# A change to a kernel

A Trainium2 kernel in raw Bass. Each change is traced through the code before it is run; then its result is given, and at the end why.

## The inputs

From the reference program:

~~~python
kernel_name = 'mk_decoder_postln_d1_seqx_r4_aee5e3'
~~~

The reference program's inputs, by name, type and shape:

~~~text
x: float32 [8, 256, 256]
ctx_1024: float32 [8, 256, 256]
L0_attn_A_log: float32 [256, 16]
L0_attn_W_B: float32 [16, 256]
L0_attn_W_C: float32 [256, 16]
L0_attn_D_skip: float32 [256]
L0_attn_log_dt: float32 [256]
L0_attn_W_in: float32 [512, 256]
L0_attn_b_in: float32 [512]
L0_attn_W_out: float32 [256, 256]
L0_attn_b_out: float32 [256]
L0_attn_ln_g: float32 [256]
L0_attn_ln_b: float32 [256]
L0_xattn_igate_w: float32 [8, 768]
L0_xattn_igate_b: float32 [8]
L0_xattn_fgate_w: float32 [8, 768]
L0_xattn_fgate_b: float32 [8]
L0_xattn_norm_w: float32 [256]
L0_ffn_gate_w: float32 [6, 256]
L0_ffn_gate_b: float32 [6]
L0_ffn_ew1: float32 [6, 256, 256]
L0_ffn_ew2: float32 [6, 256, 256]
L0_ffn_ew3: float32 [6, 256, 256]
L0_ffn_fc1: float32 [256, 256]
L0_ffn_fc2: float32 [256, 256]
L0_ffn_fc3: float32 [256, 256]
~~~

## The kernel

This version passes the check below. Parts that the changes do not touch are left out, as marked.

~~~python
import math
import concourse.bass as bass
from concourse import mybir
F32 = mybir.dt.float32
F32R = mybir.dt.float32r
BF16 = mybir.dt.bfloat16
I32 = mybir.dt.int32
ALU = mybir.AluOpType
ACT = mybir.ActivationFunctionType
X = mybir.AxisListType.X
P = 128
B, S, D = 8, 256, 256
T = B * S // P
KC = D // P
NG = 4
GT = T // NG
GN = GT * P
NS = 16
NH, DH = 8, 32
HG = P // DH
DV = DH + 1
NE = 6
EPS = 1e-5
LOG_FLOOR = -math.log(1e-8)
QK_SCALE = DH ** -0.5
MASKED = -1e30
C_LOGDT, C_DSKIP, C_BIN, C_LNG, C_LNB, C_ALOG, C_GB = 0, 2, 4, 8, 10, 12, 44
N_COLS = 46
def build(nc, x, ctx, ctx_t, cols, rows, win_t, wb_t, wc_t, wout_t, gates_t, moe_w, router_t, out):
    class Region:
        def __init__(self, start):
            self.at = start
        def __call__(self, name, shape, dt=F32):
            size = int(np_prod(shape[1:])) * (2 if dt == BF16 else 4)
            t = nc.alloc_sbuf_tensor_at(name, shape, dt, offset=self.at)
            self.at += (size + 31) // 32 * 32
            return t
    def np_prod(xs):
        n = 1
        for v in xs:
            n *= v
        return n
# ... lines 43 to 46 left out
    acc = keep("acc", [P, T, D])
# ... lines 48 to 61 left out
    col = keep("col", [P, N_COLS])
    row = keep("row", [P, 2 * D + NE])
    b_half = row[:, 0:D]
    b_out_row, norm_w_row, gate_b_row = row[:, 0:D], row[:, D:2 * D], row[:, 2 * D:]
    wb = keep("wb", [P, KC, NS])
    wc = keep("wc", [3 * NS, D])
    wc3 = keep("wc3", [3 * NS, D], F32R)
    gw = keep("gw", [P, 3 * KC, 2 * NH])
    gw_ctx = keep("gw_ctx", [P, KC, 2 * NH])
    stats = keep("stats", [P, T, 6])
    mv = keep("mv", [P, T, 2])
    rstd = keep("rstd", [P, T])
    shift = keep("shift", [P, T])
    small = keep("small", [P, T, 2 * NH])
    tok = keep("tok", [P, 4, B * NH])
    wr = keep("wr", [P, KC, NE])
    wrh = keep("wrh", [P, KC, NE], F32R)
    wrl = keep("wrl", [P, KC, NE], F32R)
    raw = keep("raw", [P, 3, KC, D])
    expert0_at = keep.at
    wh0 = keep("wh0", [P, 3, KC, D], F32R)
    wl0 = keep("wl0", [P, 3, KC, D], F32R)
    shared_at = keep.at
    ra = Region(shared_at)
    decay_pow = ra("decay_pow", [P, NS, KC, P])
    rt = Region(shared_at)
    toep = rt("toep", [P, NS, S])
    yset_at = rt.at
    rt.at += 3 * 4 * KC * GN
    ra = Region(max(ra.at, rt.at))
    xm_t = ra("xm_t", [3 * NS, B * S], F32R)
    cx_t = ra("cx_t", [P, KC, B * S])
    win = ra("win", [P, KC, 2 * D])
    ra_top = ra.at
    rw_ = Region(expert0_at)
    wih = rw_("wih", [P, KC, 2 * D], F32R)
    wil = rw_("wil", [P, KC, 2 * D], F32R)
    rs = Region(ra_top)
# ... lines 100 to 187 left out
    ps = nc.alloc_psum_tensor("ps", [P, 8, 512], F32)
    apad = nc.dram_tensor("apad", [NS, 3 * P], F32).ap()
    gd = nc.dram_tensor("gd", [2, B, NH, S], F32).ap()
    md = nc.dram_tensor("md", [2, B, NH, NH, S], F32).ap()
    names = {}
    def sem(name):
        assert name not in names
        names[name] = nc.alloc_semaphore(name)
        return names[name]
    def wait(eng, s, n):
        if not isinstance(n, int) or n > 0:
            eng.wait_ge(s, n)
    s_col, s_row, s_win, s_wb, s_wc, s_wout, s_gw, s_wr, s_cxt = (
        sem(f"loaded_{n}") for n in ("col", "row", "win", "wb", "wc", "wout", "gw", "wr", "cxt"))
# ... lines 202 to 218 left out
    s_dtm, s_bias, s_bin2, s_winf, s_wih, s_wil, s_woh, s_wol, s_gwc = (
        sem(n) for n in ("dt_mean_copied", "bias_summed", "bias_made", "win_scaled", "win_hi", "win_lo", "wout_hi",
                         "wout_lo", "gate_ctx_weights"))
# ... lines 222 to 249 left out
    s_fst, s_fag, s_fve, s_frs, s_fout, s_store = (
        sem(n) for n in ("stats_out", "aggr_out", "vareps_out", "rstd_out", "out_made", "out_stored"))
    U = 4 * (NE + 1)
    def tile_ps(bank, k):
        return ps[:, bank, k * P:(k + 1) * P]
    def gate_ps(t):
        return ps[:, 6, t * 2 * NH:(t + 1) * 2 * NH]
    block_cm = nc.Block()
    with block_cm as block:
        @block.sync
        def _(sp):
            xv = x.rearrange("(t p) d -> p t d", p=P)
            sp.dma_start(col[:], cols).then_inc(s_col, 16)
            sp.dma_start(x_tm[:, 0:GT, :], xv[:, 0:GT, :]).then_inc(s_x[0], 16)
            sp.dma_start(win[:], win_t.rearrange("(c p) n -> p c n", p=P)).then_inc(s_win, 16)
            for n in range(1, NG):
                sp.dma_start(x_tm[:, n * GT:(n + 1) * GT, :], xv[:, n * GT:(n + 1) * GT, :]).then_inc(s_x[n], 16)
            sp.dma_start(wb[:], wb_t.rearrange("(c p) n -> p c n", p=P)).then_inc(s_wb, 16)
            sp.dma_start(row[:], rows.partition_broadcast(P)).then_inc(s_row, 16)
            for k in range(3):
                sp.dma_start(wc[k * NS:(k + 1) * NS, :], wc_t).then_inc(s_wc, 16)
            sp.dma_start(wout[:], wout_t.rearrange("(c p) n -> p c n", p=P)).then_inc(s_wout, 16)
            sp.dma_start(gw[:], gates_t.rearrange("(c p) n -> p c n", p=P)).then_inc(s_gw, 16)
            sp.dma_start(cx_t[:], ctx_t.rearrange("(c p) n -> p c n", p=P)).then_inc(s_cxt, 16)
            sp.dma_start(wr[:], router_t.rearrange("(c p) n -> p c n", p=P)).then_inc(s_wr, 16)
            sp.wait_ge(s_const, 1)
            sp.dma_start(apad[:, 0:P], zpad[:]).then_inc(s_pad, 16)
            sp.wait_ge(s_amt_sb, 1)
            sp.dma_start(bass.AP(apad.tensor, P, [[P, 2], [3 * P, NS], [1, P]]), amean_t[:]).then_inc(s_pad, 16)
            sp.wait_ge(s_pad, 32)
            sp.dma_start(toep[:], bass.AP(apad.tensor, 1, [[1, P], [3 * P, NS], [1, S]])).then_inc(s_toep, 16)
            sp.dma_start(raw[:], moe_w[0].rearrange("m (c p) n -> p m c n", p=P)).then_inc(s_raw, 16)
            cxv = ctx_t.rearrange("(c h p) n -> p c h n", h=HG, p=DH)
            ctv = ctx.rearrange("(t p) d -> p t d", p=P)
            def load_k(i, b):
                for h in range(HG):
                    sp.dma_start(kbd[i][h * DH:(h + 1) * DH, :, h, :], cxv[:, :, h, bass.ds(b * S, S)])\
                        .then_inc(s_in[i], 16)
            def load_ctx_q(i, b):
                sp.dma_start(ctb[i][:], ctv[:, bass.ds(b * 2, 2), :]).then_inc(s_in[i], 16)
                sp.dma_start(qb[i][:], xq_t[:, :, bass.ds(b * S, S)]).then_inc(s_in[i], 16)
            def load_gates(i, b):
                sp.dma_start(decl[i][0:2 * NH, :].bitcast(F32),
                             bass.AP(gd.tensor, b * (NH * S), [[B * NH * S, 2], [S, NH], [1, S]])).then_inc(s_in[i], 16)
                sp.dma_start(decr[i][2 * NH:, :, :].rearrange("p h n -> p (h n)").bitcast(F32),
                             bass.AP(md.tensor, b * (NH * NH * S),
                                     [[B * NH * NH * S, 2], [NH * S, NH], [1, NH * S]])).then_inc(s_in[i], 16)
            sp.wait_ge(s_kz, 2)
            sp.dma_start(md.rearrange("a b h k n -> (a b h k n)").rearrange("(p n) -> p n", p=P),
                         kbd[0][:].rearrange("p c h n -> p (c h n)")).then_inc(s_zero, 16)
# ... lines 300 to 327 left out
            for e in range(1, NE + 1):
                sp.wait_ge(s_wl, 3 * e)
                sp.dma_start(raw[:], moe_w[e].rearrange("m (c p) n -> p m c n", p=P)).then_inc(s_raw, 16)
            ov = out.rearrange("(t p) d -> p t d", p=P)
            for lo_, hi_ in ((0, GT), (GT, 2 * GT), (2 * GT, 3 * GT), (3 * GT, T - 2), (T - 2, T)):
                sp.wait_ge(s_fout, hi_)
                sp.dma_start(ov[:, lo_:hi_, :], acc[:, lo_:hi_, :]).then_inc(s_store, 16)
            sp.wait_ge(s_store, 16 * (NG + 1))
        @block.gpsimd
        def _(pool):
# ... lines 338 to 350 left out
            def rsqrt(eps_sem, n, lo, hi, src, done):
                pool.wait_ge(eps_sem, n)
                gp.tensor_tensor(src[:, lo:hi], src[:, lo:hi], pow_e[:, 0:hi - lo], ALU.pow).then_inc(done, 1)
# ... lines 354 to 362 left out
            pool.wait_ge(s_woh, 1)
            gp.tensor_tensor(wol[:], wout[:], woh[:].bitcast(F32), ALU.subtract).then_inc(s_wol, 1)
            gp.memset(mask_b[:], 0.0).then_inc(s_const, 1)
            gp.memset(ident_b[:], 0.0).then_inc(s_const, 1)
# ... lines 367 to 393 left out
            def root_and_shift(n):
                rsqrt(s_ve1, n + 1, n * GT, (n + 1) * GT, rstd, s_rs1)
                pool.wait_ge(s_rs1, n + 1)
                gs = slice(n * GT, (n + 1) * GT)
                pool.wait_ge(s_neg, n + 1)
                gp.tensor_tensor(shift[:, gs], shift[:, gs], rstd[:, gs], ALU.mult).then_inc(s_shift, 1)
# ... lines 400 to 418 left out
            def values(b, i):
                pool.wait_ge(s_vm, b + 1)
                gp.tensor_tensor(vb[i][:, :, :, 0:DH],
                                 ctb[i][:, :, :].rearrange("p c (h d) -> p c h d", h=NH),
                                 vmean[:, :, :].unsqueeze(3).broadcast_to([P, 2, NH, DH]),
                                 ALU.subtract).then_inc(s_vb, 1)
                pool.wait_ge(s_vb, b + 1)
                wait(pool, s_st, b)
                gp.tensor_tensor(wv[:], vb[i][:, 0, :, :],
                                 tok[:, 3, bass.ds(b * NH, NH)].unsqueeze(2).broadcast_to([P, NH, DV]),
                                 ALU.mult).then_inc(s_wv, 1)
            def head_root(b):
                pool.wait_ge(s_var_step, b * 3 + 3)
                gp.tensor_tensor(rsd[:].rearrange("p a h -> p (a h)"), var[:].rearrange("p a h -> p (a h)"),
                                 pow_e[:, 0:2 * NH], ALU.pow).then_inc(s_rsd, 1)
            def residual(b):
                pool.wait_ge(s_hn, b + 1)
                hnv = hn[:].rearrange("p a h d -> p a (h d)")
                gp.tensor_tensor(hnv, hnv, norm_w_row.unsqueeze(1).broadcast_to([P, 2, D]), ALU.mult)\
                    .then_inc(s_hw, 1)
                pool.wait_ge(s_hw, b + 1)
                gp.tensor_tensor(x_tm[:, bass.ds(b * 2, 2), :], hnv, x1[:, bass.ds(b * 2, 2), :],
                                 ALU.add).then_inc(s_r2, 1)
            def norm2_root(b, i):
                pool.wait_ge(lns[1]["vareps"], b + 1)
                gp.tensor_tensor(rstd[:, 2 * i:2 * i + 2], rstd[:, 2 * i:2 * i + 2], pow_e[:, 0:2], ALU.pow)\
                    .then_inc(lns[1]["rstd"], 1)
            values(0, 0)
            values(1, 1)
            def pool_step(b, i):
                if not isinstance(b, int) or b >= 3:
                    norm2_root(b - 3, 1 - i)
                if not isinstance(b, int) or b >= 2:
                    residual(b - 2)
                if not isinstance(b, int) or b < B - 1:
                    values(b + 1, 1 - i)
                head_root(b - 1)
# ... lines 456 to 465 left out
            for u in range(U):
                e, n = divmod(u, 4)
                for f in range(KC):
# ... lines 469 to 472 left out
                    gp.tensor_tensor(hl[u % 2][:, f, :], hbuf[:, f, :], hh[u % 2][:, f, :].bitcast(F32),
                                     ALU.subtract).then_inc(s_hl, 1)
                if u == 0:
                    residual(B - 1)
# ... lines 477 to 485 left out
        def _(act):
            sc = nc.scalar
            act.wait_ge(s_col, 16)
            sc.activation(dt[:], col[:, C_LOGDT:C_LOGDT + KC], ACT.Exp).then_inc(s_edt, 1)
            act.wait_ge(s_decay_step, 1)
            sc.activation(log_a[:], log_a[:], ACT.Exp).then_inc(s_ea, 1)
            act.wait_ge(s_decay_step, 4)
            sc.activation(half_pow[:, :, :, 1], log_a[:], ACT.Exp, scale=float(P)).then_inc(s_p128, 1)
            def powers(q):
                act.wait_ge(s_dmul, q + 1)
                v = decay_pow[:, 4 * q:4 * q + 4, :, :]
                sc.activation(v, v, ACT.Exp).then_inc(s_dexp, 1)
            def hi_parts(ln, n, first_bank, after=None):
                for c in range(KC):
                    act.wait_ge(ln["turned"], KC * n + c + 1)
                    sc.activation(xh[:, c, n * GN:(n + 1) * GN], ps[:, first_bank + c, :], ACT.Copy)\
                        .then_inc(ln["hi"], 1)
            def x_proj(n):
                for j in range(KC):
                    act.wait_ge(s_proj, KC * n + j + 1)
                    act.wait_ge(s_bin2, 1)
                    sc.activation(xq_t[:, j, n * GN:(n + 1) * GN], ps[:, 2 + j, :], ACT.Identity,
                                  bias=b_in2[:, j:j + 1]).then_inc(s_projc, 1)
            def gate_z(n, c):
                act.wait_ge(s_zp, KC * n + c + 1)
                sc.activation(z_t[:, c, n * GN:(n + 1) * GN], ps[:, 4 + c, :], ACT.Silu,
                              bias=b_in2[:, KC + c:KC + c + 1]).then_inc(s_zc, 1)
            powers(0)
            powers(1)
            act.wait_ge(s_winf, KC)
            sc.activation(wih[:], win[:], ACT.Copy).then_inc(s_wih, 1)
            act.wait_ge(s_bias, 1)
            sc.activation(dt_mean[:], ps[:, 7, 32:33], ACT.Copy).then_inc(s_dtm, 1)
            hi_parts(lns[0], 0, 0)
            powers(2)
            hi_parts(lns[0], 1, 4)
            powers(3)
            x_proj(0)
            hi_parts(lns[0], 2, 0)
            act.wait_ge(s_amean, 1)
            sc.activation(amean[:], ps[:, 7, 0:2 * NS], ACT.Copy).then_inc(s_am_sb, 1)
            x_proj(1)
            act.wait_ge(s_am_t, 1)
            sc.activation(amean_t[:], ps[0:2 * NS, 7, 64:64 + P], ACT.Copy).then_inc(s_amt_sb, 1)
            hi_parts(lns[0], 3, 4)
            x_proj(2)
            x_proj(3)
            gate_z(0, 0)
            gate_z(0, 1)
            act.wait_ge(s_mir, 1)
            sc.activation(bmir[:].rearrange("p c s b -> p (c s b)"), ps[:, 0, 0:2 * NS * B], ACT.Copy)\
                .then_inc(s_mirc, 1)
            gate_z(1, 0)
# ... lines 539 to 541 left out
            act.wait_ge(s_conv, 1)
            sc.activation(xmh[:].rearrange("p c s b -> p (c s b)"), ps[:, 1, 0:2 * NS * B], ACT.Copy).then_inc(s_xm, 1)
            act.wait_ge(s_xm, 1)
            for k in (0, 2):
                sc.activation(xm3[:, :, k, :, :].rearrange("p c s b -> p c (s b)"),
                              xmh[:].bitcast(F32).rearrange("p c s b -> p c (s b)"), ACT.Copy).then_inc(s_xm, 1)
            gate_z(3, 0)
            gate_z(3, 1)
            for n in range(NG):
                act.wait_ge(s_xmt, n + 1)
                sc.activation(xm_t[:, n * GN:(n + 1) * GN], ps[0:3 * NS, n, :], ACT.Copy).then_inc(s_xmtc, 1)
            for n in range(NG + 2):
                if n < NG:
                    for c in range(KC):
                        act.wait_ge(s_y, KC * n + c + 1)
                        wait(act, s_o, 2 * (n - 1))
                        sc.activation(yh[n % 2][:, c, :], ybuf[n % 2][:, c, :], ACT.Copy).then_inc(s_yh, 1)
                if n >= 2:
                    act.wait_ge(s_shift, n - 1)
# ... lines 561 to 563 left out
                    for c in range(KC):
                        act.wait_ge(s_x1t, KC * (n - 2) + c + 1)
                        sc.activation(xq_t[:, c, (n - 2) * GN:(n - 1) * GN], ps[:, c, :], ACT.Copy).then_inc(s_q, 1)
            sc.activation(fa[0:1, 0:1], ident[0:1, 0:1], ACT.Exp).then_inc(s_fa, 1)
            act.wait_ge(s_g, NG)
            sc.activation(small[:].rearrange("p t g -> p (t g)"), ps[:, 6, 0:T * 2 * NH], ACT.Copy)\
                .then_inc(s_gc, 1)
            act.wait_ge(s_gt, 1)
            sc.activation(fa[:], ps[:, 7, S:2 * S], ACT.Abs, bias=col[:, C_GB + 1:C_GB + 2]).then_inc(s_fa, 1)
            act.wait_ge(s_fa, 2)
            sc.activation(fe[:], fa[:], ACT.Exp, scale=-1.0).then_inc(s_fe, 1)
# ... lines 575 to 582 left out
            def act_step(b, i, first=False):
                def decay(gi):
                    g_ = b * 4 + gi
                    act.wait_ge(s_sc, g_ + 1)
                    wait(act, s_c, g_ - 1)
                    sc.activation(dec[:, gi % 2, :, :].rearrange("p h s -> p (h s)"), ps[:, gi % 2, :],
                                  ACT.Exp).then_inc(s_dec, 1)
# ... lines 590 to 597 left out
                sc.activation(nm[i][:, 0, :, :].rearrange("p h d -> p (h d)"), ps[:, 4, 0:NH * DV],
                              ACT.Copy).then_inc(s_n0, 1)
            def square(b, i):
                act.wait_ge(s_n0, b + 1)
                act.wait_ge(s_n1, b + 1)
                sc.activation(sq[:], nm[i][:, :, :, 0:DH], ACT.Square).then_inc(s_sq, 1)
# ... lines 604 to 613 left out
            def silu(u):
                for f in range(KC):
                    act.wait_ge(s_ab, KC * u + f + 1)
                    wait(act, s_h, KC * (u - 1) + f + 1)
                    sc.activation(sil[:, f, :], ps[:, 2 * f, :], ACT.Silu).then_inc(s_sil, 1)
                    act.wait_ge(s_h, KC * u + f + 1)
                    wait(act, s_yr, 2 * (u - 1))
                    sc.activation(hh[u % 2][:, f, :], hbuf[:, f, :], ACT.Copy).then_inc(s_hh, 1)
            silu(0)
            hi_parts(lns[1], 2, 6)
# ... lines 624 to 636 left out
        def _(dve):
            v = nc.vector
            def moments(n, src, sems, negate=False, tiles=None):
                st, ag, ve, rs_ = sems
                lo_, hi_ = tiles or (n * GT, (n + 1) * GT)
                for t in range(lo_, hi_):
                    v.bn_stats(stats[:, t, :], src[:, t, :]).then_inc(st, 1)
                for t in range(lo_, hi_):
                    dve.wait_ge(st, t + 1)
                    v.bn_aggr(mv[:, t, :], stats[:, t, :]).then_inc(ag, 1)
                dve.wait_ge(ag, hi_)
                if negate:
                    v.tensor_scalar(shift[:, lo_:hi_], mv[:, lo_:hi_, 0], -1.0, None, ALU.mult).then_inc(s_neg, 1)
                v.tensor_scalar(rstd[:, lo_:hi_], mv[:, lo_:hi_, 1], EPS, None, ALU.add).then_inc(ve, 1)
            def normalise(n, src, sems, done_norm, dst, tiles=None):
                lo_, hi_ = tiles or (n * GT, (n + 1) * GT)
                dve.wait_ge(sems[3], n + 1)
                for t in range(lo_, hi_):
                    v.tensor_scalar(dst(t), src[:, t, :], mv[:, t, 0:1], rstd[:, t:t + 1],
                                    ALU.subtract, ALU.mult).then_inc(done_norm, 1)
            def stats_of(n, src, sems, done_norm, dst):
                moments(n, src, sems)
                normalise(n, src, sems, done_norm, dst)
            v.memset(inv_d[:], 1.0 / D).then_inc(s_inv, 1)
            dve.wait_ge(s_col, 16)
            v.tensor_scalar(log_a[:], col[:, C_ALOG:C_ALOG + KC * NS].rearrange("p (c s) -> p c s", c=KC),
                            80.0, None, ALU.min).then_inc(s_decay_step, 1)
            dve.wait_ge(s_edt, 1)
            v.tensor_scalar(dt[:], dt[:], 1e-4, 1.0, ALU.max, ALU.min).then_inc(s_decay_step, 1)
# ... lines 666 to 674 left out
            v.memset(half_pow[:, :, :, 0], 1.0 / D).then_inc(s_inv, 1)
            def exponents(q):
                dims = [P, 4, KC, P]
                v.tensor_tensor(decay_pow[:, 4 * q:4 * q + 4, :, :],
                                tsteps[:].unsqueeze(1).unsqueeze(1).broadcast_to(dims),
                                log_a[:, :, 4 * q:4 * q + 4].rearrange("p c s -> p s c").unsqueeze(3)
                                .broadcast_to(dims), ALU.mult).then_inc(s_dmul, 1)
            def lo_parts(ln, n, first_bank):
                for c in range(KC):
                    dve.wait_ge(ln["hi"], KC * n + c + 1)
                    v.tensor_tensor(xl[:, c, n * GN:(n + 1) * GN], ps[:, first_bank + c, :],
                                    xh[:, c, n * GN:(n + 1) * GN].bitcast(F32), ALU.subtract)\
                        .then_inc(ln["lo"], 1)
            ln = lns[0]
            ln1_sems = (ln["stats"], ln["aggr"], ln["vareps"], ln["rstd"])
            def moments1(n):
                dve.wait_ge(s_x[n], 16)
                moments(n, x_tm, ln1_sems)
            def normalise1(n):
                normalise(n, x_tm, ln1_sems, ln["normed"], lambda t: x1[:, t, :])
            exponents(0)
            moments1(0)
            exponents(1)
            normalise1(0)
            dve.wait_ge(s_p128, 1)
            v.tensor_scalar(half_pow[:, :, :, 1], half_pow[:, :, :, 1], 1.0 / D, None, ALU.mult)\
                .then_inc(s_decay_step, 1)
            dve.wait_ge(s_win, 16)
            dve.wait_ge(s_bias, 1)
            v.tensor_tensor(b_in2[:], ps[:, 7, 200:204], col[:, C_BIN:C_BIN + 4], ALU.add).then_inc(s_bin2, 1)
            for c in range(KC):
                v.tensor_scalar(win[:, c, :], win[:, c, :], col[:, C_LNG + c:C_LNG + c + 1], None, ALU.mult)\
                    .then_inc(s_winf, 1)
            moments1(1)
            dve.wait_ge(s_wih, 1)
            v.tensor_tensor(wil[:], win[:], wih[:].bitcast(F32), ALU.subtract).then_inc(s_wil, 1)
            exponents(2)
            lo_parts(ln, 0, 0)
            normalise1(1)
            exponents(3)
            moments1(2)
            lo_parts(ln, 1, 4)
            normalise1(2)
            moments1(3)
            normalise1(3)
            lo_parts(ln, 2, 0)
            dve.wait_ge(s_row, 16)
            v.tensor_scalar(b_half, b_out_row, 0.5, None, ALU.mult).then_inc(s_bhalf, 1)
            lo_parts(ln, 3, 4)
            dve.wait_ge(s_wc, 3 * 16)
            v.tensor_copy(wc3[:], wc[:]).then_inc(s_wc3, 1)
            dve.wait_ge(s_wc3, 1)
            lo = slice(2 * NS, 3 * NS)
            v.tensor_tensor(wc3[lo, :], wc[lo, :], wc3[lo, :].bitcast(F32), ALU.subtract).then_inc(s_wc3, 1)
            dve.wait_ge(s_bp, NG)
            dve.wait_ge(s_dtm, 1)
            v.tensor_scalar(bproj[:].rearrange("p c s b -> p (c s b)"), ps[:, 7, 2 * NS * B:4 * NS * B], dt_mean[:, 0:1],
                            None, ALU.mult).then_inc(s_bps, 1)
            dve.wait_ge(s_xm, 1)
            v.tensor_tensor(xm3[:, :, 1, :, :].rearrange("p c s b -> p c (s b)"),
                            ps[:, 1, 0:2 * NS * B].rearrange("p (c n) -> p c n", c=2),
                            xmh[:].bitcast(F32).rearrange("p c s b -> p c (s b)"), ALU.subtract).then_inc(s_xm3, 1)
            dve.wait_ge(s_zp, KC * NG)
            dve.wait_ge(s_zc, KC * NG)
# ... lines 739 to 771 left out
            dve.wait_ge(s_fl, 1)
            v.tensor_tensor(ls[:], fm[:], fl[:], ALU.subtract).then_inc(s_row_step, 1)
            dve.wait_ge(s_row_step, 2)
            v.tensor_tensor_scan(fcum[:], ones[:], ls[:], 0.0, ALU.mult, ALU.add).then_inc(s_row_step, 1)
# ... lines 776 to 780 left out
            H = B * NH
            v.tensor_copy(gm[:, 0, :], g[:]).then_inc(s_gh, 1)
            dve.wait_ge(s_row_step, 5)
            v.tensor_scalar(nmx[:], mx[:], -1.0, None, ALU.mult).then_inc(s_row_step, 1)
            dve.wait_ge(s_gh, 1)
            v.tensor_tensor(gm[H:, 0, :], g[H:, :], gm[H:, 0, :].bitcast(F32), ALU.subtract).then_inc(s_gl, 1)
            dve.wait_ge(s_row_step, 6)
            v.tensor_copy(gm[:, 1, :], nmx[:]).then_inc(s_gh, 1)
            v.tensor_scalar(nr127[:], mx[:, P - 1:P], -1.0, None, ALU.mult).then_inc(s_row_step, 1)
            dve.wait_ge(s_gh, 2)
            v.tensor_tensor(gm[H:, 1, :], nmx[H:, :], gm[H:, 1, :].bitcast(F32), ALU.subtract).then_inc(s_gl, 1)
            v.tensor_tensor(mld[:], fcum[:], mx[:], ALU.add).then_inc(s_row_step, 1)
            dve.wait_ge(s_tt, 1)
            v.tensor_copy(tok[:, 0:3, :].rearrange("p k r -> p (k r)"), ps[:, 6, 0:3 * H]).then_inc(s_tok, 1)
            v.tensor_scalar(tok[:, 3, :], ps[:, 6, 3 * H:4 * H], QK_SCALE, None, ALU.mult).then_inc(s_tok, 1)
            def head_means(b, i):
                dve.wait_ge(s_in[i], (b + (2 - i)) * (B * 8) if not isinstance(b, int) else 128 * (b // 2 + 1))
                wait(dve, s_vm, b)
                v.tensor_reduce(vsum[:], ctb[i][:].rearrange("p c (h d) -> p c h d", h=NH), X, ALU.add)\
                    .then_inc(s_vs, 1)
                dve.wait_ge(s_vs, b + 1)
                wait(dve, s_vb, b)
                v.tensor_scalar(vmean[:], vsum[:], 1.0 / DH, None, ALU.mult).then_inc(s_vm, 1)
            def decayed(b, gi):
                g_ = b * 4 + gi
                dve.wait_ge(s_dec, g_ + 1)
                wait(dve, s_num, g_ - 3)
                v.scalar_tensor_tensor(cmat[:, gi, :, :].rearrange("p h s -> p (h s)"),
                                       ps[:, 2 + gi % 2, :], QK_SCALE,
                                       dec[:, gi % 2, :, :].rearrange("p h s -> p (h s)"),
                                       ALU.mult, ALU.mult).then_inc(s_c, 1)
            def mask_state(b):
                dve.wait_ge(s_st, b + 1)
                wait(dve, s_int, b)
                v.tensor_tensor(state[:].rearrange("p c h d -> p c (h d)"),
                                ps[:, 7, 0:2 * HG * DV].rearrange("p (c n) -> p c n", c=KC),
                                block_mask[:].rearrange("p h d -> p (h d)").unsqueeze(1)
                                .broadcast_to([P, KC, HG * DV]), ALU.mult).then_inc(s_sbd, 1)
            def carried(b):
                dve.wait_ge(s_int, b + 1)
                v.tensor_tensor(carry[:], ps[:, 6, 0:NH * DV].rearrange("p (h d) -> p h d", h=NH),
                                tok[:, 2, bass.ds(b * NH, NH)].unsqueeze(2).broadcast_to([P, NH, DV]),
                                ALU.mult).then_inc(s_car, 1)
            def normaliser(b, i):
                dve.wait_ge(s_car, b + 1)
                dve.wait_ge(s_num, b * 4 + 4)
                v.tensor_tensor(nm[i][:, 1, :, :].rearrange("p h d -> p (h d)"), ps[:, 5, 0:NH * DV],
                                carry[:].rearrange("p h d -> p (h d)"), ALU.add).then_inc(s_n1, 1)
                dve.wait_ge(s_n1, b + 1)
                dve.wait_ge(s_n0, b + 1)
                v.tensor_tensor(nrm[:], nm[i][:, :, :, DH], tok[:, 0:2, bass.ds(b * NH, NH)], ALU.max)\
                    .then_inc(s_norm_step, 1)
                dve.wait_ge(s_norm_step, b * 5 + 1)
                v.scalar_tensor_tensor(nrm[:], nm[i][:, :, :, DH], -1.0, nrm[:], ALU.mult, ALU.max)\
                    .then_inc(s_norm_step, 1)
                dve.wait_ge(s_norm_step, b * 5 + 2)
                v.tensor_scalar(nrm[:], nrm[:], 1e-6, None, ALU.add).then_inc(s_norm_step, 1)
                dve.wait_ge(s_norm_step, b * 5 + 3)
                v.reciprocal(rec[:], nrm[:]).then_inc(s_norm_step, 1)
                dve.wait_ge(s_norm_step, b * 5 + 4)
                v.tensor_tensor(rec2[:], rec[:], rec[:], ALU.mult).then_inc(s_norm_step, 1)
            def variance(b):
                dve.wait_ge(s_sq, b + 1)
                v.tensor_reduce(ssum[:], sq[:], X, ALU.add).then_inc(s_var_step, 1)
                dve.wait_ge(s_var_step, b * 3 + 1)
                dve.wait_ge(s_norm_step, b * 5 + 5)
                v.tensor_tensor(ssum[:], ssum[:], rec2[:], ALU.mult).then_inc(s_var_step, 1)
                dve.wait_ge(s_var_step, b * 3 + 2)
                v.tensor_scalar(var[:], ssum[:], 1.0 / DH, EPS, ALU.mult, ALU.add).then_inc(s_var_step, 1)
            def head_norm(b, i):
                dve.wait_ge(s_rsd, b + 1)
                v.tensor_tensor(rr[:], rsd[:], rec[:], ALU.mult).then_inc(s_rr, 1)
                dve.wait_ge(s_rr, b + 1)
                v.tensor_tensor(hn[:], nm[i][:, :, :, 0:DH], rr[:].unsqueeze(3).broadcast_to([P, 2, NH, DH]),
                                ALU.mult).then_inc(s_hn, 1)
            ln = lns[1]
            def stats2(b, i):
                for k in range(2):
                    v.bn_stats(stats[:, 2 * i + k, :], x_tm[:, bass.ds(b * 2 + k, 1), :]
                               .rearrange("p t d -> p (t d)")).then_inc(ln["stats"], 1)
            def moments2(b, i):
                for k in range(2):
                    v.bn_aggr(mv[:, 2 * i + k, :], stats[:, 2 * i + k, :]).then_inc(ln["aggr"], 1)
                dve.wait_ge(ln["aggr"], b * 2 + 2)
                v.tensor_scalar(rstd[:, 2 * i:2 * i + 2], mv[:, 2 * i:2 * i + 2, 1], EPS, None, ALU.add)\
                    .then_inc(ln["vareps"], 1)
            def normalise2(b, i):
                dve.wait_ge(ln["rstd"], b + 1)
                for k in range(2):
                    v.tensor_scalar(acc[:, bass.ds(b * 2 + k, 1), :].rearrange("p t d -> p (t d)"),
                                    x_tm[:, bass.ds(b * 2 + k, 1), :].rearrange("p t d -> p (t d)"),
                                    mv[:, 2 * i + k, 0:1], rstd[:, 2 * i + k:2 * i + k + 1],
                                    ALU.subtract, ALU.mult).then_inc(ln["normed"], 1)
            def dve_step(b, i):
                dynamic = not isinstance(b, int)
                decayed(b, 0)
                decayed(b, 1)
                if dynamic or b >= 2:
                    head_norm(b - 2, i)
                if dynamic or b >= 1:
                    normaliser(b - 1, 1 - i)
                if dynamic or 1 <= b < B - 1:
                    head_means(b + 1, 1 - i)
                mask_state(b)
                decayed(b, 2)
                if dynamic or b >= 1:
                    variance(b - 1)
                if dynamic or b >= 3:
                    normalise2(b - 3, 1 - i)
                if dynamic or b >= 2:
                    dve.wait_ge(s_r2, b - 1)
                decayed(b, 3)
                if dynamic or b >= 2:
                    stats2(b - 2, i)
                    dve.wait_ge(ln["stats"], b * 2 - 2)
                carried(b)
                if dynamic or b >= 2:
                    moments2(b - 2, i)
            dve.wait_ge(s_tok, 2)
            head_means(0, 0)
            head_means(1, 1)
            for b in range(3):
# ... lines 903 to 907 left out
            def hidden(u, fs=range(KC)):
                for f in fs:
                    dve.wait_ge(s_sil, KC * u + f + 1)
                    wait(dve, s_hl, KC * (u - 1) + f + 1)
                    v.tensor_tensor(hbuf[:, f, :], sil[:, f, :], ps[:, 2 * f + 1, :], ALU.mult).then_inc(s_h, 1)
            def accumulate(u, ks=range(GT)):
                e, n = divmod(u, 4)
                for k in ks:
                    t = n * GT + k
                    dve.wait_ge(s_yr, 2 * u + k // 2 + 1)
                    y = ps[:, 4 + k // 2, (k % 2) * D:(k % 2 + 1) * D]
                    if e == 0:
                        v.tensor_tensor(acc[:, t, :], y, acc[:, t, :], ALU.add).then_inc(s_acc, 1)
                    else:
                        dve.wait_ge(s_acc, GT * (u - 4) + k + 1)
                        v.scalar_tensor_tensor(acc[:, t, :], y, ge[:, t, e - 1:e], acc[:, t, :],
                                               ALU.mult, ALU.add).then_inc(s_acc, 1)
            out_sems = (s_fst, s_fag, s_fve, s_frs)
            def finish(n):
                dve.wait_ge(s_acc, GT * (U - 4 + n + 1))
                stats_of(n, acc, out_sems, s_fout, lambda t: acc[:, t, :])
            bc = [P, T, NE]
            step = [0]
            def then(ins):
                step[0] += 1
                ins.then_inc(s_gate, 1)
                dve.wait_ge(s_gate, step[0])
            def add_gate_bias():
                dve.wait_ge(s_lg, NG + 1)
                then(v.tensor_tensor(lg[:], ps[:, 7, 0:T * NE].rearrange("p (t e) -> p t e", t=T),
                                     gate_b_row.unsqueeze(1).broadcast_to(bc), ALU.add))
            def gating():
                dve.wait_ge(s_pexp, 1)
                then(v.tensor_scalar(pe_[:], pe_[:], 1.0, None, ALU.add))
                then(v.reciprocal(pr[:], pe_[:]))
                def pick(p, m, onehot_out):
                    then(v.tensor_reduce(m[:], p[:], X, ALU.max))
                    then(v.tensor_tensor(eq[:], p[:], m[:].unsqueeze(2).broadcast_to(bc), ALU.is_equal))
                    then(v.tensor_tensor(kk[:], eq[:], prio[:].unsqueeze(1).broadcast_to(bc), ALU.mult))
                    then(v.tensor_reduce(km[:], kk[:], X, ALU.max))
                    then(v.tensor_tensor(onehot_out[:], kk[:], km[:].unsqueeze(2).broadcast_to(bc), ALU.is_equal))
# ... lines 949 to 965 left out
            stats2(B - 2, 0)
            dve.wait_ge(ln["stats"], T - 2)
            moments2(B - 2, 0)
            hidden(0, [1])
# ... lines 970 to 974 left out
            stats2(B - 1, 1)
            dve.wait_ge(ln["stats"], T)
            moments2(B - 1, 1)
            accumulate(0)
            normalise2(B - 1, 1)
            hidden(2)
            lo_parts(ln, 3, 6)
            accumulate(1)
            for u in range(3, U):
                hidden(u)
                if u == 4:
                    add_gate_bias()
                elif u == 5:
                    gating()
                if u == U - 1:
                    for f in range(KC):
                        dve.wait_ge(s_hh, KC * u + f + 1)
                        v.tensor_tensor(hl[u % 2][:, f, :], hbuf[:, f, :], hh[u % 2][:, f, :].bitcast(F32),
                                        ALU.subtract).then_inc(s_hl_last, 1)
                accumulate(u - 1)
                if u - 1 >= U - 4:
                    finish(u - 1 - (U - 4))
            for k in range(2):
                accumulate(U - 1, range(2 * k, 2 * k + 2))
                dve.wait_ge(s_acc, GT * U - 2 + 2 * k)
                moments(NG - 1, acc, out_sems, tiles=(T - GT + 2 * k, T - GT + 2 * k + 2))
            for k in range(2):
                normalise(NG - 1 + k, acc, out_sems, s_fout, lambda t: acc[:, t, :],
                          tiles=(T - GT + 2 * k, T - GT + 2 * k + 2))
        @block.tensor
        def _(pe):
            te = nc.tensor
            def three(out_, wh_, wl_, rh_, rl_, first, last):
                te.matmul(out_, wh_, rh_, start=first, stop=False)
                te.matmul(out_, wl_, rh_, start=False, stop=False)
                return te.matmul(out_, wh_, rl_, start=False, stop=last)
            pe.wait_ge(s_ident, 2)
            pe.wait_ge(s_inv, 1)
            pe.wait_ge(s_decay_step, 2)
            for c in range(KC):
                te.matmul(ps[:, 7, 32:33], inv_d[:], dt[:, c:c + 1], start=c == 0, stop=c == KC - 1)
            pe.wait_ge(s_win, 16)
            for j in range(4):
                for c in range(KC):
                    last = te.matmul(ps[:, 7, 200 + j:201 + j], win[:, c, j * P:(j + 1) * P],
                                     col[:, C_LNB + c:C_LNB + c + 1], start=c == 0, stop=c == KC - 1)
            last.then_inc(s_bias, 1)
            def turn(lnx, n, src, first_bank, banks_read):
                pe.wait_ge(lnx["normed"], GT * (n + 1))
                wait(pe, lnx["lo"], banks_read)
                for c in range(KC):
                    for k in range(GT):
                        last_ = te.transpose(tile_ps(first_bank + c, k), src[:, n * GT + k, c * P:(c + 1) * P],
                                             ident[:])
                    last_.then_inc(lnx["turned"], 1)
            def project(n, j, c):
                sl = slice(n * GN, (n + 1) * GN)
                return three(ps[:, 2 + j, :], wih[:, c, j * P:(j + 1) * P], wil[:, c, j * P:(j + 1) * P],
                             xh[:, c, sl], xl[:, c, sl], c == 0, c == KC - 1)
            def project_x(n, j):
                pe.wait_ge(lns[0]["lo"], KC * (n + 1))
                pe.wait_ge(s_wil, 1)
                wait(pe, s_projc, KC * (n - 1) + j + 1)
                for c in range(KC):
                    last_ = project(n, j, c)
                last_.then_inc(s_proj, 1)
            def project_z(n, j, c):
                pe.wait_ge(lns[0]["lo"], KC * NG)
                wait(pe, s_zc, KC * (n - 1) + j + 1)
                last_ = project(n, KC + j, c)
                if c == KC - 1:
                    last_.then_inc(s_zp, 1)
            def b_proj(t):
                pe.wait_ge(s_projc, KC * (t // GT + 1))
                pe.wait_ge(s_wb, 16)
                pe.wait_ge(s_amt_sb, 1)
                o = 2 * NS * B + (t % 2) * NS * B + t // 2
                for c in range(KC):
                    last_ = te.matmul(ps[:, 7, o:o + (NS - 1) * B + 1:B], xq_t[:, c, t * P:(t + 1) * P], wb[:, c, :],
                                      start=c == 0, stop=c == KC - 1)
                if t % GT == GT - 1:
                    last_.then_inc(s_bp, 1)
            def decay_sums(first, last):
                for s in range(first, last):
                    pe.wait_ge(s_dexp, s // 4 + 1)
                    for c in range(KC):
                        last_ = te.matmul(ps[:, 7, s:s + 2 * NS:NS], decay_pow[:, s, c, :], half_pow[:, c, s, :],
                                          start=c == 0, stop=c == KC - 1)
                return last_
            def context_gates(t):
                pe.wait_ge(s_gwc, 1)
                pe.wait_ge(s_cxt, 16)
                for c in range(KC):
                    te.matmul(gate_ps(t), cx_t[:, c, t * P:(t + 1) * P], gw_ctx[:, c, :],
                              start=t == 0 and c == 0, stop=False)
            turn(lns[0], 0, x1, 0, 0)
            pe.wait_ge(s_bin2, 1)
            pe.wait_ge(s_dtm, 1)
            pe.wait_ge(s_decay_step, 6)
# ... lines 1074 to 1129 left out
            def mix(n):
                pe.wait_ge(s_xmtc, n + 1)
                pe.wait_ge(s_wc3, 2)
                pe.wait_ge(s_zc, KC * NG)
                for c in range(KC):
                    wait(pe, s_u, KC * (n - 1) + c + 1)
                    te.matmul(ps[:, 4 + c, :], wc3[:, c * P:(c + 1) * P], xm_t[:, n * GN:(n + 1) * GN],
                              start=True, stop=True).then_inc(s_wcd, 1)
            def out_project(n):
                pe.wait_ge(s_xmtc, NG)
                pe.wait_ge(s_wol, 1)
                pe.wait_ge(s_yl, KC * (n + 1))
                for k in range(GT):
                    wait(pe, s_r, 2 * (n - 1) + k // 2 + 1)
                    for c in range(KC):
                        last_ = three(ps[:, 2 + k // 2, (k % 2) * D:(k % 2 + 1) * D], yh[n % 2][:, c, k * P:(k + 1) * P],
                                      yl[n % 2][:, c, k * P:(k + 1) * P], woh[:, c, :], wol[:, c, :], c == 0, c == KC - 1)
                    if k % 2:
                        last_.then_inc(s_o, 1)
            def turn_x1(n):
                pe.wait_ge(s_x1, GT * (n + 1))
                wait(pe, s_q, KC * n)
                for c in range(KC):
                    for k in range(GT):
                        last_ = te.transpose(tile_ps(c, k), x1[:, n * GT + k, c * P:(c + 1) * P], ident[:])
                    last_.then_inc(s_x1t, 1)
            def gates(n):
                pe.wait_ge(s_q, KC * (n + 1))
                for t in range(n * GT, (n + 1) * GT):
                    for c in range(KC):
                        last_ = te.matmul(gate_ps(t), xq_t[:, c, t * P:(t + 1) * P], gw[:, c, :],
                                          start=False, stop=t == T - 1 and c == KC - 1)
                last_.then_inc(s_g, 1)
# ... lines 1163 to 1180 left out
            H = B * NH
# ... lines 1182 to 1204 left out
            def numerator(b, i, gi):
                c, hg = divmod(gi, 2)
                pe.wait_ge(s_c, b * 4 + (gi + 1))
                pe.wait_ge(s_vb, b + 1)
                wait(pe, s_n1 if c else s_n0, b)
                for h in range(HG):
                    hd = hg * HG + h
                    last_ = te.matmul(ps[:, 4 + c, hd * DV:(hd + 1) * DV], cmat[:, gi, h, :],
                                      vb[i][:, c, hd, :], start=True, stop=True)
                last_.then_inc(s_num, 1)
            def state_sum(b, i):
                pe.wait_ge(s_wv, b + 1)
                wait(pe, s_sbd, b)
                for hg in range(2):
                    last_ = te.matmul(ps[:, 7, hg * HG * DV:(hg + 1) * HG * DV], ctb[i][:, 0, hg * P:(hg + 1) * P],
                                      wv[:, hg * HG:(hg + 1) * HG, :].rearrange("p h d -> p (h d)"),
                                      start=True, stop=True)
                last_.then_inc(s_st, 1)
            def carry_sum(b, i):
                pe.wait_ge(s_sbd, b + 1)
                wait(pe, s_car, b)
                for hg in range(2):
                    last_ = te.matmul(ps[:, 6, hg * HG * DV:(hg + 1) * HG * DV], qb[i][:, hg, P:S],
                                      state[:, hg, :, :].rearrange("p h d -> p (h d)"), start=True, stop=True)
                last_.then_inc(s_int, 1)
# ... lines 1230 to 1264 left out
            def down(u):
                e, n = divmod(u, 4)
                pe.wait_ge(s_hl if u < U - 1 else s_hl_last, KC * (u + 1) if u < U - 1 else KC)
                for k in range(GT):
                    wait(pe, s_acc, GT * (u - 1) + 2 * (k // 2) + 2)
                    for f in range(KC):
                        last_ = three(ps[:, 4 + k // 2, (k % 2) * D:(k % 2 + 1) * D],
                                      hh[u % 2][:, f, k * P:(k + 1) * P], hl[u % 2][:, f, k * P:(k + 1) * P],
                                      wh[e % 2][:, 2, f, :], wl[e % 2][:, 2, f, :], f == 0, f == KC - 1)
                    if k % 2:
                        last_.then_inc(s_yr, 1)
            def logits(n):
                pe.wait_ge(s_wr2, 2)
                wait(pe, s_lgc, n - 1)
                for c in range(KC):
                    sl = slice(n * GN, (n + 1) * GN)
                    last_ = three(ps[0:NE, 6 + n % 2, :], wrh[:, c, :], wrl[:, c, :], xh[:, c, sl], xl[:, c, sl],
                                  c == 0, c == KC - 1)
                last_.then_inc(s_lg, 1)
# ... lines 1284 to 1318 left out
def split_expert(pool, gp, nc, raw, wh, wl, s_raw, s_wh, s_wl, e):
    pool.wait_ge(s_raw, 16 * (e + 1))
    for m in range(3):
        gp.tensor_copy(wh[e % 2][:, m], raw[:, m]).then_inc(s_wh, 1)
        pool.wait_ge(s_wh, 3 * e + m + 1)
        gp.tensor_tensor(wl[e % 2][:, m], raw[:, m], wh[e % 2][:, m].bitcast(F32), ALU.subtract).then_inc(s_wl, 1)
def kernel(**inputs):
# ... lines 1326 to 1330 left out
    def by_part(v):
        return v.reshape(-1, P).T
    def per_row(v):
        return np.tile(v, 2 * B).reshape(P, 1)
# ... lines 1335 to 1355 left out
    args = [nc.dram_tensor(k, v.shape, mb.dt.from_np(v.dtype), kind="ExternalInput").ap() for k, v in arrays.items()]
    o = nc.dram_tensor("out_x", (B * S, D), mb.dt.float32, kind="ExternalOutput").ap()
# ... lines 1358 to 1361 left out
~~~

## The check

Each version is built for the chip and then run in the instruction-level simulator with its race detector on. The run must end, and the outputs must be finite and agree with the reference within bounds. A version can fail by a data race, a semaphore race, a deadlock, NaN or inf, wrong values, a read of memory that it has not written, or a refusal by the build. The simulator fills memory that was never written with NaN and refuses most reads of bytes that still belong to an earlier tile. The race detector takes semaphore waits and drains, with what follows from them, as order. Queue order serves between TensorE's matmuls and transposes, except in the row-tile case below; on another engine it does not order a compute instruction's write after an earlier compute instruction's read, whatever the distance. It also counts as data races, when nothing orders them, two engines on one PSUM bank and 32-partition quadrant, reads included; two matmuls from different row tiles of one tiling mode into one bank and quadrant; and two Pool instructions in which different Q7 cores both read or both write the same 16 partitions, the cores being counted from each operand's start partition. A wait on an engine's compute instruction covers its earlier compute instructions. Most reads of SBUF or PSUM bytes last written under another tensor's name are refused, padding included.

## Change 1, to the kernel above

~~~diff
--- before.py
+++ after.py
@@ -78,6 +78,7 @@
     wrh = keep("wrh", [P, KC, NE], F32R)
     wrl = keep("wrl", [P, KC, NE], F32R)
     raw = keep("raw", [P, 3, KC, D])
+    winf = raw[:, 0:2, :, :].rearrange("p m c d -> p (m c d)").rearrange("p (c n) -> p c n", c=KC)
     expert0_at = keep.at
     wh0 = keep("wh0", [P, 3, KC, D], F32R)
     wl0 = keep("wl0", [P, 3, KC, D], F32R)
@@ -278,6 +279,7 @@
             sp.dma_start(bass.AP(apad.tensor, P, [[P, 2], [3 * P, NS], [1, P]]), amean_t[:]).then_inc(s_pad, 16)
             sp.wait_ge(s_pad, 32)
             sp.dma_start(toep[:], bass.AP(apad.tensor, 1, [[1, P], [3 * P, NS], [1, S]])).then_inc(s_toep, 16)
+            sp.wait_ge(s_wil, 1)
             sp.dma_start(raw[:], moe_w[0].rearrange("m (c p) n -> p m c n", p=P)).then_inc(s_raw, 16)
             cxv = ctx_t.rearrange("(c h p) n -> p c h n", h=HG, p=DH)
             ctv = ctx.rearrange("(t p) d -> p t d", p=P)
@@ -511,12 +513,12 @@
                 sc.activation(z_t[:, c, n * GN:(n + 1) * GN], ps[:, 4 + c, :], ACT.Silu,
                               bias=b_in2[:, KC + c:KC + c + 1]).then_inc(s_zc, 1)
             powers(0)
-            powers(1)
             act.wait_ge(s_winf, KC)
-            sc.activation(wih[:], win[:], ACT.Copy).then_inc(s_wih, 1)
-            act.wait_ge(s_bias, 1)
+            sc.activation(wih[:], winf, ACT.Copy).then_inc(s_wih, 1)
+            act.wait_ge(s_bin2, 1)
             sc.activation(dt_mean[:], ps[:, 7, 32:33], ACT.Copy).then_inc(s_dtm, 1)
             hi_parts(lns[0], 0, 0)
+            powers(1)
             powers(2)
             hi_parts(lns[0], 1, 4)
             powers(3)
@@ -694,22 +696,22 @@
                 normalise(n, x_tm, ln1_sems, ln["normed"], lambda t: x1[:, t, :])
             exponents(0)
             moments1(0)
+            dve.wait_ge(s_win, 16)
+            for c in range(KC):
+                v.tensor_scalar(winf[:, c, :], win[:, c, :], col[:, C_LNG + c:C_LNG + c + 1], None, ALU.mult)\
+                    .then_inc(s_winf, 1)
+            normalise1(0)
             exponents(1)
-            normalise1(0)
+            dve.wait_ge(s_wih, 1)
+            v.tensor_tensor(wil[:], winf, wih[:].bitcast(F32), ALU.subtract).then_inc(s_wil, 1)
             dve.wait_ge(s_p128, 1)
             v.tensor_scalar(half_pow[:, :, :, 1], half_pow[:, :, :, 1], 1.0 / D, None, ALU.mult)\
                 .then_inc(s_decay_step, 1)
-            dve.wait_ge(s_win, 16)
             dve.wait_ge(s_bias, 1)
             v.tensor_tensor(b_in2[:], ps[:, 7, 200:204], col[:, C_BIN:C_BIN + 4], ALU.add).then_inc(s_bin2, 1)
-            for c in range(KC):
-                v.tensor_scalar(win[:, c, :], win[:, c, :], col[:, C_LNG + c:C_LNG + c + 1], None, ALU.mult)\
-                    .then_inc(s_winf, 1)
+            lo_parts(ln, 0, 0)
+            exponents(2)
             moments1(1)
-            dve.wait_ge(s_wih, 1)
-            v.tensor_tensor(wil[:], win[:], wih[:].bitcast(F32), ALU.subtract).then_inc(s_wil, 1)
-            exponents(2)
-            lo_parts(ln, 0, 0)
             normalise1(1)
             exponents(3)
             moments1(2)
@@ -879,9 +881,9 @@
                     head_norm(b - 2, i)
                 if dynamic or b >= 1:
                     normaliser(b - 1, 1 - i)
+                mask_state(b)
                 if dynamic or 1 <= b < B - 1:
                     head_means(b + 1, 1 - i)
-                mask_state(b)
                 decayed(b, 2)
                 if dynamic or b >= 1:
                     variance(b - 1)
@@ -923,9 +925,11 @@
                         v.scalar_tensor_tensor(acc[:, t, :], y, ge[:, t, e - 1:e], acc[:, t, :],
                                                ALU.mult, ALU.add).then_inc(s_acc, 1)
             out_sems = (s_fst, s_fag, s_fve, s_frs)
-            def finish(n):
+            def moments3(n):
                 dve.wait_ge(s_acc, GT * (U - 4 + n + 1))
-                stats_of(n, acc, out_sems, s_fout, lambda t: acc[:, t, :])
+                moments(n, acc, out_sems)
+            def normalise3(n):
+                normalise(n, acc, out_sems, s_fout, lambda t: acc[:, t, :])
             bc = [P, T, NE]
             step = [0]
             def then(ins):
@@ -992,12 +996,20 @@
                         v.tensor_tensor(hl[u % 2][:, f, :], hbuf[:, f, :], hh[u % 2][:, f, :].bitcast(F32),
                                         ALU.subtract).then_inc(s_hl_last, 1)
                 accumulate(u - 1)
-                if u - 1 >= U - 4:
-                    finish(u - 1 - (U - 4))
+                if u == U - 3:
+                    moments3(0)
+                    normalise3(0)
+                elif u == U - 2:
+                    moments3(1)
+                elif u == U - 1:
+                    normalise3(1)
+                    moments3(2)
             for k in range(2):
                 accumulate(U - 1, range(2 * k, 2 * k + 2))
                 dve.wait_ge(s_acc, GT * U - 2 + 2 * k)
                 moments(NG - 1, acc, out_sems, tiles=(T - GT + 2 * k, T - GT + 2 * k + 2))
+                if k == 0:
+                    normalise3(2)
             for k in range(2):
                 normalise(NG - 1 + k, acc, out_sems, s_fout, lambda t: acc[:, t, :],
                           tiles=(T - GT + 2 * k, T - GT + 2 * k + 2))
~~~

### Trace

**Step 1. The diff, hunk by hunk.**
- `winf`: a view of `raw[:, 0:2, :, :]` as [P, KC, 512].
- sync: `sp.wait_ge(s_wil, 1)` before the first load of `raw`.
- ACT: `powers(1)` moves behind `hi_parts(lns[0], 0, 0)`. `wih` is copied from `winf`. The `dt_mean` copy (bank 7) waits on `s_bin2`, not `s_bias`.
- DVE prologue: scaling goes to `winf` before `normalise1(0)` and no longer follows the `s_bias` wait. `wil`, the half_pow step, `b_in2`, `lo_parts(ln, 0, 0)` and `exponents(2)` are reordered.
- `dve_step`: `mask_state(b)` moves ahead of `head_means(b + 1, 1 - i)`.
- `finish` is split into `moments3` and `normalise3`.
- The last loop defers `normalise3(1)` and `normalise3(2)`.

**Step 2. Shape and bytes of `winf`.** `raw` is [P, 3, 2, 256] fp32. The slice 0:2 holds 2·2·256 = 1024 elements with strides 512, 256, 1, so it merges to one run and splits into 2 × 512. `win[:, c, :]` is 512 wide. The DVE, ACT and DVE operands are all SBUF fp32 starting at partition 0. No space is added. `expert0_at = keep.at` is taken after `raw`, so `wih` and `wil` lie behind it.

**Step 3. Who writes `winf` before it is read?** DVE writes c = 0 and 1, `s_winf` reaches 2, and ACT does `act.wait_ge(s_winf, KC)` with KC = 2. DVE's own read for `wil` follows `dve.wait_ge(s_wih, 1)`, and that ACT copy had waited on both writes. The bytes carry `raw`'s own name. Both orders are by semaphore.

**Step 4. Can the DMA overwrite `raw` too early?** It waits on `s_wil`, which follows DVE's last read. The ACT read ended before `s_wih`, which DVE had waited for. Could this wait stall sync? Earlier in the same queue sits `s_amt_sb`; that ACT copy comes after `x_proj(1)`, which needs `s_proj`, and `project_x` waits on `s_wil`. The new wait is already met by then.

**Step 5. The removed `s_bias` wait before scaling.** It kept DVE from overwriting `win` while PE read it for the bias. Now `win` is only read by DVE and PE, so no write needs the order. PE still takes the unscaled `win`, so the bias is the same value.

**Step 6. Bank 7.** PE writes columns 32 and 200..203 and increments `s_bias` on the last matmul. DVE reads 200:204 after `s_bias` and increments `s_bin2`. ACT reads 32:33. Do the two readers collide? Formerly ACT's wait on `s_winf` followed `b_in2` in DVE's queue. That implication is gone, since `winf` now precedes `b_in2`, but `act.wait_ge(s_bin2, 1)` puts ACT's read after DVE's. The Trainium skill's PSUM page counts read against read in one bank and quadrant as a collision, so this line matters. PE's next printed bank-7 work lies behind `pe.wait_ge(s_bin2, 1)` and `pe.wait_ge(s_dtm, 1)`.

**Step 7. Prologue run by hand for a cycle.** DVE: exponents(0) gives dmul 1; moments1(0); `winf`; normalise1(0) needs Pool's root; exponents(1) gives dmul 2; then it waits on `s_wih`. ACT: `p128`, powers(0) on dmul 1, `wih`. DVE passes, makes `wil`, passes `s_p128`, increments `s_decay_step`, and waits on `s_bias`, which needs only ident, inv, decay_step 2 and `s_win`. `b_in2` lets ACT copy `dt_mean`. PE `turn(0)` needs normed 4, already made. ACT hi_parts(0) fills `xh`; DVE lo_parts(0) follows each c, then exponents(2) gives dmul 3. ACT powers(1) has dmul 2, and powers(2) gets dmul 3. hi_parts(1) needs turn(1), hence normalise1(1), which DVE reaches after exponents(2) and moments1(1) without waiting on ACT. powers(3) needs exponents(3), next in DVE.

Could PE hold turn(1) behind `decay_sums`? Those lines are left out, but `s_dexp` 2 and 3 need only powers(1) and powers(2), which by the above do not wait on turn(1). `s_decay_step` 6, if PE waits there, is reached before lo_parts(0).

**Step 8. Other effects of the order.** lo_parts(0) reads banks 0 and 1 only after `ln["hi"]` for that c, so ACT has left the bank. PE rewriting banks 0 and 1 is held by `wait(pe, lnx["lo"], banks_read)` in `turn`. The half_pow scale still has its `s_p128` wait. `decay_pow` quarters are disjoint, each exp waiting on its own dmul count.

**Step 9. `mask_state(b)` before `head_means(b + 1)`.** Could `s_st` b+1 depend on `s_vm` b+2? `state_sum(b)` needs `s_wv` b+1, from `values(b)`. At b = 1 that is `values(1, 1)`, fed by the prologue's `head_means(1, 1)`, and its `s_st` 1 comes from state_sum(0). At b = 4, `values(4)` runs in pool_step(3), needing `s_vm` 5 from head_means(4) in dve_step(3). Before it there Pool wants norm2_root(0), from moments2(0) in dve_step(2), and residual(1), from head_norm(1) in dve_step(3). None lies in dve_step(4) past the mask. At b = 7 no head_means follows.

pe_step is left out; printed `numerator(b)` asks for `s_vb` b+1, not b+2. `s_sbd` b+1 now covers head_means(b) but not head_means(b+1). A reload of slot i for b+2 needs only the former among those reads. Pool's `values(b+1)` waits on `s_vm` itself. The `vsum` and `vmean` hazards keep their `s_vs`, `s_vm` and `s_vb` waits. Bank 7 remains guarded by `s_st` and `wait(pe, s_sbd, b)`.

**Step 10. The tail, U = 28.** u = 25: accumulate(24), moments3(0) with `s_acc` ≥ 100, normalise3(0). u = 26: accumulate(25), moments3(1) with `s_acc` ≥ 104. u = 27: hidden(27), accumulate(26), normalise3(1), moments3(2) with `s_acc` ≥ 108. Then k = 0: tiles 12 and 13, `s_acc` ≥ 110, moments, normalise3(2). k = 1: tiles 14 and 15, then normalise on `s_frs` 4 and 5. Stats and aggr counts run 4, 8, 12, 14, 16, matching `t + 1` and `hi_`. `s_fve` goes 1..5 in the old order, and `s_fout` still rises 4, 8, 12, 14, 16, as the store waits expect.

**Step 11. Does deferral expose a buffer or a cycle?** `stats`, `mv` and `rstd` have a slot per tile, so moments of group 2 leave group 1's values alone. The in-place write of `acc` follows `bn_stats`, whose completion DVE waited for. Accumulates touch other tiles. Pool's final roots are in left-out lines, but every `s_fve` increment comes no later in DVE's order than before, and each `s_frs` wait is no earlier. hidden(27) asks for `s_hl` of u = 26, and Pool's waits there are met by what DVE has already issued.

**Step 12. Weighing.** No fault stands. The riskiest access is the shared bank-7 read, closed by `act.wait_ge(s_bin2, 1)`; next is the reuse of `raw`, closed by `sp.wait_ge(s_wil, 1)`. What remains is an unseen reliance on removed implied orders in the left-out lines. The forecast is a pass.

Verdict before the run: it passes the check (chance of passing: 88 in 100).

### Result

The version passed the check.

## Why change 1 passed

A near version failed with a data race:

~~~text
PsumBankConflict: PSUM bank conflict (core 0): Activation READ(ps) and the earlier DVE READ(ps) both use PSUM bank 7, partitions 0-31, and nothing orders them: the earlier instruction is DVE instruction #27 and engine Activation is only synchronized with DVE instructions through #19.
Prior Instruction I-1571 : DVE TensorTensor wait:S[bias_summed]>=1 out=[dt.float32@b_in2_100_set:[[4, 128], [1, 4]]] in=[dt.float32@ps_set+3784:[[4096, 128], [1, 4]], dt.float32@col_65_set+4:[[46, 128], [1, 4]]] op=AluOpType.add  update:S[bias_made]++1
[cut]
~~~

From that version to this one:

~~~diff
--- before.py
+++ after.py
@@ -516,5 +516,5 @@
             act.wait_ge(s_winf, KC)
             sc.activation(wih[:], winf, ACT.Copy).then_inc(s_wih, 1)
-            act.wait_ge(s_bias, 1)
+            act.wait_ge(s_bin2, 1)
             sc.activation(dt_mean[:], ps[:, 7, 32:33], ACT.Copy).then_inc(s_dtm, 1)
             hi_parts(lns[0], 0, 0)
~~~

The risky spot is PSUM bank 7. DVE reads `ps[:, 7, 200:204]` to make `b_in2` and ACT reads `ps[:, 7, 32:33]` to make `dt_mean`. Before the change, DVE issued `b_in2` ahead of the scaling that raises `s_winf`, so ACT's `act.wait_ge(s_winf, KC)` also put its read after the DVE read. The change moves the scaling to `winf` ahead of `normalise1(0)`, and `b_in2` now comes later in DVE's queue. The wait on `s_winf` therefore no longer covers it.

The near version kept `act.wait_ge(s_bias, 1)`, which only says that PE has finished. Its message names the pair: the Activation read of `ps` and DVE instruction #27, the `b_in2` add that waits on `bias_summed`, with Activation synchronized only through #19. In this version `act.wait_ge(s_bin2, 1)` waits on the increment that this very add makes, so the two reads are ordered; PE's sums are covered too, since the add itself waited on `s_bias`.

The deciding rule comes from the check's text and the message: two engines on one bank and quadrant must be ordered, reads included. The Trainium skill's PSUM page agrees and reports such collisions measured on trn2. The reuse of `raw` is closed by `sp.wait_ge(s_wil, 1)`.

The trace in hindsight. The forecast was right. Step 6 decided it: it named the lost implication through `s_winf`, the read-against-read rule and the wait on `s_bin2`, which is the pair the near version's message prints. The tail numbers in step 10 recount correctly: `s_acc` 100, 104, 108, 110, and `s_fout` 4, 8, 12, 14, 16. Steps 7, 9 and 11 rested partly on left-out lines (PE's `decay_sums` order, `pe_step`, Pool's final roots); the pass settles these for the simulator only.

To carry over. When a producer is moved earlier in an engine's queue, list what its semaphore used to cover for the waiting engine. For accesses to a shared PSUM bank and quadrant, reads included, check that a remaining wait covers the other engine's last access.
